# A change to a kernel

A Trainium2 kernel in Tile for eight cores. Each change is traced through the code before it is run; then its result is given, and at the end why.

## The inputs

From the reference program:

~~~python
kernel_name = 'mk_recurrent_d1_jaxref_r8_281d79'
~~~

The reference program's inputs, by name, type and shape, before any split over the cores:

~~~text
L0_attn_x: bfloat16 [16, 256, 128]
L0_attn_Wq: bfloat16 [128, 128]
L0_attn_Aq: bfloat16 [128, 8]
L0_attn_Bq: bfloat16 [8, 128]
L0_attn_Wk: bfloat16 [128, 128]
L0_attn_Ak: bfloat16 [128, 8]
L0_attn_Bk: bfloat16 [8, 128]
L0_attn_Wv: bfloat16 [128, 128]
L0_attn_Av: bfloat16 [128, 8]
L0_attn_Bv: bfloat16 [8, 128]
L0_attn_Wp: bfloat16 [128, 128]
L0_ffn_W1: bfloat16 [8, 128, 512]
L0_ffn_b1: bfloat16 [8, 512]
L0_ffn_W2: bfloat16 [8, 512, 128]
L0_ffn_b2: bfloat16 [8, 128]
L0_ffn_Wr: bfloat16 [128, 8]
L0_ffn_br: bfloat16 [8]
~~~

## The kernel

This version passes the check below.

~~~python
import contextlib
import numpy as np
import ml_dtypes
import concourse.bass as bass
import concourse.tile as tile
from concourse import mybir
from concourse.libnrt import PhysicalAddress, get_dma_mask_from_physical, logical_to_physical_core_id
BF = mybir.dt.bfloat16
F16 = mybir.dt.float16
F32 = mybir.dt.float32
ACTF = mybir.ActivationFunctionType
OP = mybir.AluOpType
AX = mybir.AxisListType
NEG = -1.0e30
MROW = 11
MSC = 64.0
CAP = 128
def input_shard_spec():
    return {"L0_attn_x": (("core_a", "core_b", "hbm"), None, None)}
def _bc(ap, axis, n):
    shape = list(ap.shape)
    shape[axis] = n
    return ap.broadcast_to(shape)
def _consts():
    ident = np.eye(128)
    k = np.arange(32)[:, None]
    c = np.arange(32)[None, :]
    u = np.arange(224)[None, :]
    tri1 = np.where((c > k) | (k == 31), NEG, 0.0)
    win1 = np.where(k == 31, u < 96, (u - 96 == k)).astype(np.float64)
    tri2 = np.where((k > c) | (k == 0), NEG, 0.0)
    win2 = np.where(k == 0, u >= 128, (u - 96 == k)).astype(np.float64)
    mc = np.tile(np.concatenate([tri1, tri2, win1, win2], axis=1), (4, 1))
    jt = np.zeros((128, 256))
    for p in range(128):
        if p % 32 in (8, 9, 10):
            jt[p] = np.arange(256)
        if p % 32 == MROW:
            jt[p] = MSC
    start = 2.0 ** (-(2.0 ** (-(4 - 3))))
    slopes = [np.float32(start * start**i) for i in range(16)]
    al = np.zeros((128, 4), np.float32)
    for g in range(4):
        for r in range(4):
            s = np.float32(slopes[4 * g + r])
            for k in range(3):
                part = np.float32(s.astype(ml_dtypes.bfloat16))
                al[32 * r + 8 + k, g] = -part
                s = np.float32(s - part)
    rank = np.tile(8.0 - np.arange(8), (128, 1))
    base = np.tile(float(CAP) * np.arange(8), (128, 1))
    before = np.arange(128)[:, None] < np.arange(128)[None, :]
    p = np.arange(128)[:, None]
    never = 1e6 * (p % 8 >= 4)
    lo = CAP * (p // 8 * 4 + p % 4) + never
    slot = np.concatenate([p + CAP * np.arange(8), lo, lo + CAP, 0 * p + CAP * np.arange(9)], axis=1)
    return (
        np.concatenate([ident, al, rank, base], axis=1).astype(ml_dtypes.bfloat16),
        np.concatenate([jt, mc, before], axis=1).astype(ml_dtypes.bfloat16),
        np.arange(8 * CAP)[None, :].astype(np.float16),
        slot.astype(np.float32),
    )
def kernel(tc, ins, outs):
    nc = tc.nc
    x_d = ins["L0_attn_x"]
    out = outs[0]
    ca_np, cb_np, ci_np, cs_np = _consts()
    ca_d = nc.inline_tensor(ca_np, name="ca")
    cb_d = nc.inline_tensor(cb_np, name="cb")
    ci_d = nc.inline_tensor(ci_np, name="ci")
    cs_d = nc.inline_tensor(cs_np, name="cs")
    with (
        tc.sbuf_pool(name="s", bufs=1) as s,
        tc.sbuf_pool(name="w", bufs=2) as w,
        tc.psum_pool(name="pa", bufs=2) as pa,
        tc.psum_pool(name="pf", bufs=1) as pf,
        tc.psum_pool(name="pg", bufs=1) as pg,
        tc.psum_pool(name="py", bufs=1) as py,
        tc.psum_pool(name="pm", bufs=1) as pm,
    ):
        x = s.tile([128, 2, 2, 128], BF, name="x")
        ca = s.tile([128, 148], BF, name="ca")
        cb = s.tile([128, 896], BF, name="cb")
        ci = s.tile([128, 8 * CAP], F16, name="ci")
        cs = s.tile([128, 19], F32, name="cs")
        la = s.tile([128, 2, 32], BF, name="la")
        lav = s.tile([128, 32], BF, name="lav")
        lb = s.tile([64, 128], BF, name="lb")
        lbv = s.tile([8, 128], BF, name="lbv")
        wqkv = s.tile([128, 3, 128], BF, name="wqkv")
        wp = s.tile([128, 128], BF, name="wp")
        wr = s.tile([128, 8], BF, name="wr")
        br = s.tile([128, 8], BF, name="br")
        b1 = s.tile([8, 512], BF, name="b1")
        bT = s.tile([128, 8, 4], BF, name="bT")
        nbT = s.tile([128, 8, 4], BF, name="nbT")
        cst = s.tile([128, 128], BF, name="cst")
        nots = s.tile([128, 512], F16, name="nots")
        w1 = s.tile([128, 8, 512], BF, name="w1")
        w2 = s.tile([128, 8, 4, 128], BF, name="w2")
        nc.vector.memset(la[:], 0.0)
        nc.vector.memset(lav[:], 0.0)
        with tc.manual_schedule(engines={mybir.EngineType.SP, mybir.EngineType.Activation}):
            A = [ins["L0_attn_A" + n] for n in "qkv"]
            B = [ins["L0_attn_B" + n] for n in "qkv"]
            W = [ins["L0_attn_W" + n] for n in "qkv"]
            nc.sync.dma_start(out=x[:], in_=x_d[:, :, :].rearrange("b (p c) d -> p b c d", c=2))
            nc.scalar.dma_start(out=ca[:], in_=ca_d[:, :])
            nc.gpsimd.dma_start(out=la[:, 0, 0:8], in_=A[0][:, :])
            nc.sync.dma_start(out=wqkv[:, 0], in_=W[0][:, :])
            nc.scalar.dma_start(out=la[:, 1, 0:8], in_=A[1][:, :])
            nc.sync.dma_start(out=wqkv[:, 1], in_=W[1][:, :])
            nc.scalar.dma_start(out=lav[:, 0:8], in_=A[2][:, :])
            nc.scalar.preload_act_table_set("natural_log_exp_and_others")
            for i in range(3):
                nc.gpsimd.dma_start(out=lb[32 * i : 32 * i + 8, :] if i < 2 else lbv[:], in_=B[i][:, :])
            nc.sync.dma_start(out=wqkv[:, 2], in_=W[2][:, :])
            nc.sync.dma_start(out=wr[:], in_=ins["L0_ffn_Wr"][:, :])
            nc.sync.dma_start(out=cb[:], in_=cb_d[:, :])
            nc.sync.dma_start(out=br[:], in_=_bc(ins["L0_ffn_br"][:].unsqueeze(0), 0, 128))
            nc.sync.dma_start(out=ci[:], in_=_bc(ci_d[:, :], 0, 128))
            nc.sync.dma_start(out=cs[:], in_=cs_d[:, :])
            nc.sync.dma_start(out=wp[:], in_=ins["L0_attn_Wp"][:, :])
            for h in range(2):
                es = slice(4 * h, 4 * h + 4)
                nc.sync.dma_start(out=w1[:, es], in_=ins["L0_ffn_W1"][es].rearrange("e d h -> d e h"))
                nc.sync.dma_start(out=w2[:, es], in_=ins["L0_ffn_W2"][es].rearrange("e (p c) d -> p e c d", c=4))
        ident = ca[:, 0:128]
        alb = ca[:, 128:132]
        rank = ca[:, 132:140]
        base = ca[:, 140:148]
        before = cb[:, 768:896]
        jt = cb[:, 0:256]
        tri = cb[:, 256:320].rearrange("p (m c) -> p m c", m=2)
        win = cb[:, 320:768].rearrange("p (m u) -> p m u", m=2)
        wz = s.tile([128, 512], BF, name="wz")
        ones = s.tile([128, 128], BF, name="ones")
        every = [s.tile([128, 7, 256], BF, name=f"every{b}") for b in range(2)]
        nc.vector.memset(wz[:], 0.0)
        eps = s.tile([128, 1], F32, name="eps")
        nc.vector.memset(eps[:], 1e-5)
        psel = s.tile([128, 16, 32], BF, name="psel")
        nc.vector.memset(psel[:], 0.0)
        nc.vector.memset(ones[:], 1.0)
        nc.vector.memset(every[0][:], 0.0)
        nc.vector.memset(every[1][:, 3:7], 0.0)
        nc.gpsimd.tensor_copy(psel[:, :, 0:8], ident.rearrange("p (h d) -> p h d", d=8))
        psel = psel[:].rearrange("p h d -> p (h d)")
        nm = [s.tile([128, 128], BF, name=f"nm{i}") for i in range(2)]
        v1 = s.tile([128, 4, 16, 9], F16, name="v1")
        pz = py.tile([128, 512], F32, name="pz", tag="y")
        def pre(n):
            for _ in range(n):
                nc.tensor.matmul(pz[:], wz[:, 0:128], wz[:], start=True, stop=True)
        pre(6)
        al = s.tile([128, 4], F32, name="al")
        st = s.tile([128, 4, 6], F32, name="st")
        mv = s.tile([128, 4, 2], F32, name="mv")
        ve = s.tile([128, 4], F32, name="ve")
        rstd = s.tile([128, 4], F32, name="rstd")
        xn = s.tile([128, 4, 128], F16, name="xn")
        xc = x[:].rearrange("p b c d -> p (b c) d")
        aT = s.tile([64, 128], BF, name="aT")
        aTv = s.tile([32, 128], BF, name="aTv")
        xT = s.tile([128, 4, 128], BF, name="xT")
        we = s.tile([128, 3, 128], F16, name="we")
        wqT = s.tile([128, 512], F16, name="wqT")
        wkT = s.tile([128, 512], F16, name="wkT")
        wvT = s.tile([128, 128], F16, name="wvT")
        xnT = s.tile([128, 2, 256], F16, name="xnT")
        xnT2 = xnT[:].rearrange("d b t -> d (b t)")
        wpT = s.tile([128, 128], BF, name="wpT")
        mcs = s.tile([128, 4, 8], F32, name="mcs")
        lgc = s.tile([128, 4, 8], F32, name="lgc")
        rls = s.tile([128, 5, 8], F32, name="rls")
        pavs = s.tile([128, 128], F32, name="pavs")
        lmx = s.tile([128, 4], F32, name="lmx")
        eqm = s.tile([128, 4, 8], F32, name="eqm")
        idx = s.tile([128, 4], BF, name="idx")
        oh = s.tile([128, 4, 8], BF, name="oh")
        pc = s.tile([128, 4, 8], F32, name="pc")
        sid = s.tile([128, 4], F32, name="sid")
        sidh = s.tile([128, 4], F16, name="sidh")
        sidb = s.tile([128, 512], F16, name="sidb")
        flag = s.tile([128, 1], mybir.dt.int32, name="flag")
        qT = [s.tile([128, 2, 256], F16, name=f"qT{g}") for g in range(4)]
        kT = [s.tile([128, 2, 256], F16, name=f"kT{g}") for g in range(4)]
        with tc.manual_schedule(
            engines={mybir.EngineType.PE, mybir.EngineType.DVE, mybir.EngineType.Activation, mybir.EngineType.Pool}
        ):
            for c in range(4):
                nc.vector.bn_stats(st[:, c], xc[:, c])
            for c in range(4):
                nc.vector.bn_aggr(mv[:, c], st[:, c])
            nc.scalar.activation(ve[:], mv[:, :, 1], ACTF.Ln, bias=eps[:])
            nc.scalar.activation(rstd[:], ve[:], ACTF.Exp, scale=-0.5)
            nc.vector.tensor_copy(al[:], alb)
            paT = pf.tile([64, 128], BF, name="paT", tag="f")
            nc.tensor.transpose(paT[:], la[:].rearrange("p n r -> p (n r)"), ident)
            nc.vector.tensor_scalar(aT[:], paT[:], 2.0, None, OP.mult)
            pt = pg.tile([128, 4, 128], BF, name="pt", tag="g")
            for c in range(4):
                nc.tensor.transpose(pt[:, c], xc[:, c], ident)
            nc.scalar.copy(xT[:], pt[:])
            pab = pa.tile([128, 2, 512], F32, name="pab", tag="a")
            pav = pm.tile([128, 192], F32, name="pav", tag="m")
            for i in range(2):
                nc.tensor.matmul(pab[:, i, 0:128], aT[32 * i : 32 * i + 8, :], lb[32 * i : 32 * i + 8, :], start=True, stop=True)
            paTv = pav[0:32, 128:192].bitcast(BF)
            nc.tensor.transpose(paTv, lav[:], ident)
            pre(1)
            nc.vector.tensor_tensor(we[:, 0:2], pab[:, :, 0:128], wqkv[:, 0:2], OP.add)
            pwq = pf.tile([128, 512], F32, name="pwq", tag="f")
            nc.tensor.matmul(pwq[:], we[:, 0], psel, start=True, stop=True)
            pwk = pg.tile([128, 512], F32, name="pwk", tag="g")
            nc.tensor.matmul(pwk[:], we[:, 1], psel, start=True, stop=True)
            prl = pa.tile([128, 2, 512], F32, name="prl", tag="a")
            rl = prl[:, 0, 0:40].rearrange("p (n e) -> p n e", e=8)
            for c in range(4):
                nc.tensor.matmul(rl[:, c], xT[:, c], wr[:], start=True, stop=True)
            nc.tensor.matmul(rl[:, 4], ones[:], wr[:], start=True, stop=True)
            for c in range(4):
                nc.vector.tensor_scalar(xn[:, c], xc[:, c], mv[:, c, 0:1], rstd[:, c : c + 1], OP.subtract, OP.mult)
            ptn0 = py.tile([128, 2, 128], F32, name="ptn0", tag="y")
            for c in range(2):
                nc.tensor.matmul(ptn0[:, c], xn[:, c], ident, start=True, stop=True)
            nc.scalar.activation(wqT[:], pwq[:], ACTF.Copy, scale=1.0 / np.sqrt(8.0))
            nc.vector.tensor_copy(wkT[:], pwk[:])
            for _ in range(2):
                nc.tensor.matmul(prl[:, 1], wz[:, 0:128], wz[:], start=True, stop=True)
            nc.scalar.copy(rls[:], rl)
            nc.scalar.copy(xnT[:, 0].rearrange("d (p c) -> d p c", c=2), ptn0[:].rearrange("d c p -> d p c"))
            nc.scalar.activation(aTv[:], paTv, ACTF.Copy, scale=2.0)
            nc.gpsimd.memset(v1[:], 1.0)
            nc.gpsimd.memset(every[1][:, 0:3], 0.0)
            for i in range(2):
                nc.gpsimd.memset(nm[i][:], 0.0)
            nc.gpsimd.memset(cst[:], 0.0)
            nc.gpsimd.memset(nots[:], 1.0)
            def qproj(g, bank, b0=0, b1=2):
                pq = bank[0].tile([128, 512], F32, name="pq", tag=bank[1])
                n = 256 * (b1 - b0)
                xs = xnT[:, b0:b1].rearrange("d b t -> d (b t)")
                nc.tensor.matmul(pq[:, 0:n], wqT[:, g * 128 : g * 128 + 128], xs, start=True, stop=True)
                nc.scalar.activation(
                    qT[g][:, b0:b1].rearrange("p b t -> p (b t)"), pq[:, 0:n], ACTF.Identity, bias=al[:, g : g + 1]
                )
            def kproj(g, bank, eng=None, b0=0, b1=2):
                pk = bank[0].tile([128, 512], F32, name="pk", tag=bank[1])
                n = 256 * (b1 - b0)
                xs = xnT[:, b0:b1].rearrange("d b t -> d (b t)")
                pkv = pk[:, 0:n].rearrange("p (b t) -> p b t", t=256)
                nc.tensor.matmul(pk[:, 0:n], wkT[:, g * 128 : g * 128 + 128], xs, start=True, stop=eng is not None)
                if eng is not None:
                    eng.tensor_tensor(kT[g][:, b0:b1], pkv, _bc(jt.unsqueeze(1), 1, b1 - b0), OP.add)
                else:
                    nc.tensor.matmul(pk[:, 0:n], ident, _bc(jt.unsqueeze(1), 1, b1 - b0), start=False, stop=True)
                    nc.scalar.copy(kT[g][:, b0:b1], pkv)
            qproj(0, (pf, "f"), 0, 1)
            kproj(0, (pg, "g"), nc.vector, 0, 1)
            ptn1 = py.tile([128, 2, 128], F32, name="ptn1", tag="y")
            for c in range(2):
                nc.tensor.matmul(ptn1[:, c], xn[:, 2 + c], ident, start=True, stop=True)
            nc.tensor.matmul(pav[:, 0:128], aTv[0:8, :], lbv[:], start=True, stop=True)
            nc.scalar.copy(pavs[:], pav[:, 0:128])
            nc.scalar.copy(xnT[:, 1].rearrange("d (p c) -> d p c", c=2), ptn1[:].rearrange("d c p -> d p c"))
            rankb = _bc(rank.unsqueeze(1), 1, 4)
            nc.gpsimd.tensor_tensor(mcs[:], _bc(mv[:, :, 0:1], 2, 8), _bc(rls[:, 4:5], 1, 4), OP.mult)
            nc.gpsimd.tensor_tensor(lgc[:], rls[:, 0:4], mcs[:], OP.subtract)
            nc.gpsimd.tensor_tensor(lgc[:], lgc[:], _bc(rstd[:].unsqueeze(2), 2, 8), OP.mult)
            nc.gpsimd.tensor_tensor(lgc[:], lgc[:], _bc(br[:].unsqueeze(1), 1, 4), OP.add)
            def top():
                nc.vector.tensor_reduce(lmx[:], lgc[:], axis=AX.X, op=OP.max)
            def ranks():
                nc.vector.tensor_tensor(eqm[:], lgc[:], _bc(lmx[:].unsqueeze(2), 2, 8), OP.is_equal)
                nc.vector.tensor_tensor(eqm[:], eqm[:], rankb, OP.mult)
            def first():
                nc.vector.tensor_reduce(idx[:], eqm[:], axis=AX.X, op=OP.max)
            def onehot():
                nc.vector.tensor_tensor(oh[:], rankb, _bc(idx[:].unsqueeze(2), 2, 8), OP.is_equal)
            nc.gpsimd.tensor_tensor(we[:, 2], pavs[:], wqkv[:, 2], OP.add)
        nc.sync.dma_start(out=bT[:], in_=ins["L0_ffn_b1"][:, :].rearrange("e (p c) -> p e c", c=4))
        nc.sync.dma_start(out=b1[:], in_=ins["L0_ffn_b1"][:, :])
        nc.gpsimd.tensor_scalar(nbT[:], bT[:], -1.0, None, OP.mult)
        nc.sync.dma_start(out=cst[32:40], in_=ins["L0_ffn_b2"][:, :])
        sel = s.tile([128, 4, 8 * CAP], F16, name="sel")
        selT = s.tile([128, 8, 512], F16, name="selT")
        xg = s.tile([128, 8 * CAP], F16, name="xg")
        Y = s.tile([128, 8, 128], BF, name="Y")
        yacc = {}
        b1v = b1[:].rearrange("e (p c) -> e p c", c=4)
        def positions():
            pp = pf.tile([128, 5, 8], F32, name="pp", tag="f")
            nc.tensor.matmul(pp[:, 0:4], before, oh[:], start=True, stop=False, skip_group_check=True)
            for k in range(1, 5):
                nc.tensor.matmul(pp[:, k:5], ones[:], oh[:, 0 : 5 - k], start=False, stop=k == 4, skip_group_check=True)
            return pp
        def slots(pp):
            nc.vector.scalar_tensor_tensor(
                pc[:], pp[:, 0:4], CAP - 2.0, _bc(base.unsqueeze(1), 1, 4), OP.min, OP.add
            )
            nc.vector.tensor_reduce(flag[:], pp[:, 4], axis=AX.X, op=OP.max)
            nc.vector.tensor_tensor(pc[:], pc[:], oh[:], OP.mult)
        def slot_ids():
            nc.vector.tensor_reduce(sid[:], pc[:], axis=AX.X, op=OP.add)
            nc.vector.tensor_copy(sidh[:], sid[:])
        def bcast_slots():
            ps = pf.tile([128, 2, 2, 128], F32, name="psid", tag="f")
            for c in range(4):
                nc.tensor.matmul(
                    ps[:, c // 2, c % 2], _bc(sidh[:, c : c + 1], 1, 128), ident, start=True, stop=True
                )
            nc.scalar.copy(sidb[:].rearrange("d (b p c) -> d b c p", b=2, c=2), ps[:])
        def vproj():
            ps = pg.tile([128, 4, 128], F32, name="pv", tag="g")
            for c in range(4):
                nc.tensor.matmul(ps[:, c], xnT2[:, c * 128 : c * 128 + 128], wvT[:], start=True, stop=True)
            nc.scalar.copy(v1[:, :, :, 0:8], ps[:].rearrange("p c (h d) -> p c h d", d=8))
        def select(c, h):
            cols = slice(512 * h, 512 * h + 512)
            nc.vector.tensor_scalar(sel[:, c, cols], ci[:, cols], sid[:, c : c + 1], None, OP.is_equal)
        def selectT(eng, e):
            eng.tensor_scalar(selT[:, e], sidb[:], cs[:, e : e + 1], None, OP.is_equal)
        def absent():
            lt = w.tile([16, 512], F16, name="lt", bufs=1)
            nc.gpsimd.tensor_scalar(lt[:], sidb[0:16], cs[0:16, 8:9], None, OP.is_lt)
            nc.gpsimd.tensor_scalar(nots[0:16], sidb[0:16], cs[0:16, 9:10], None, OP.is_ge)
            nc.gpsimd.tensor_tensor(nots[0:16], nots[0:16], lt[:], OP.add)
        def gather(h, cs_):
            if 0 in cs_:
                yacc["x"] = (pf, py)[h].tile([128, 512], F32, name="pxg", tag="fy"[h])
            ps = yacc["x"]
            cols = slice(512 * h, 512 * h + 512)
            for c in cs_:
                nc.tensor.matmul(ps[:], xn[:, c], sel[:, c, cols], start=c == 0, stop=c == 3)
            if 3 not in cs_:
                return
            nc.scalar.copy(xg[:, cols], ps[:])
        hs = {}
        def up(e):
            ps = pf.tile([128, 4, 128], F32, name="ph", tag="f")
            w1v = w1[:, e].rearrange("d (p c) -> d p c", c=4)
            for c in range(4):
                nc.tensor.matmul(ps[:, c], w1v[:, :, c], xg[:, CAP * e : CAP * e + CAP], start=True, stop=True)
            h = w.tile([128, 4, 128], BF, name="h", bufs=3)
            nc.scalar.copy(h[:, :, CAP - 1], bT[:, e])
            n = CAP - 1
            nc.vector.tensor_tensor(h[:, :, 0:n], ps[:, :, 0:n], _bc(nbT[:, e].unsqueeze(2), 2, n), OP.max)
            hs[e] = h
        def down(e):
            q, i = divmod(e, 4)
            if i == 0:
                yacc["g"] = pg.tile([128, 4, 128], F32, name="pY", tag="g")
            ps = yacc["g"]
            for c in range(4):
                nc.tensor.matmul(ps[:, i], hs[e][:, c], w2[:, e, c], start=c == 0, stop=c == 3)
            if i % 2 == 1:
                nc.scalar.copy(Y[:, e - 1 : e + 1], ps[:, i - 1 : i + 1])
            if i == 3:
                (nc.gpsimd if q else nc.sync).dma_start(
                    out=cst[8 * q : 8 * q + 8], in_=Y[CAP - 2 : CAP, 4 * q : 4 * q + 4],
                )
        def unsort(e):
            if e == 0:
                yacc["y"] = py.tile([128, 512], F32, name="yT", tag="y")
            nc.tensor.matmul(yacc["y"][:], Y[:, e], selT[:, e], start=e == 0, stop=False)
        def consts():
            nc.tensor.matmul(yacc["y"][:], cst[:], nots[:], start=False, stop=True)
        def dense():
            yT = yacc["y"]
            nc.tensor.matmul(yT[:], wz[:, 0:128], wz[:], start=True, stop=False, skip_group_check=True)
            with tc.For_i(0, 8) as e:
                ge = w.tile([128, 512], F16, name="ge", bufs=1)
                xm = w.tile([128, 512], F16, name="xm", bufs=1)
                lo, hi = cs[:, bass.ds(e + 10, 1)], cs[:, bass.ds(e + 11, 1)]
                nc.vector.tensor_scalar(ge[:], sidb[:], lo, None, OP.is_ge)
                nc.vector.scalar_tensor_tensor(ge[:], sidb[:], hi, ge[:], OP.is_lt, OP.mult)
                nc.vector.tensor_tensor(xm[:], ge[:], xnT2, OP.mult)
                w1v = w1[:, bass.ds(e, 1)].rearrange("d o (p c) -> d (o p) c", c=4)
                for c in range(4):
                    ps = pf.tile([128, 512], F32, name="phd", tag="f")
                    nc.tensor.matmul(ps[:], w1v[:, :, c], xm[:], start=True, stop=False)
                    nc.tensor.matmul(ps[:], b1v[:, :, c], _bc(ident[0:8, bass.ds(e, 1)], 1, 512), start=False, stop=True)
                    h = w.tile([128, 512], BF, name="hd", bufs=2)
                    nc.scalar.activation(h[:], ps[:], ACTF.Relu)
                    w2v = w2[:, bass.ds(e, 1), c].rearrange("d o p -> d (o p)")
                    nc.tensor.matmul(yT[:], w2v, h[:], start=False, stop=False, skip_group_check=True)
            nc.vector.memset(cst[0:16], 0.0)
            warm(12, pf)
        mx = [s.tile([128, 4, 4, 3], F32, name=f"mx{b}") for b in range(2)]
        def rows(n):
            b, m = divmod(n, 8)
            return b, m // 2, (m % 2) ^ (m // 4)
        def masks(S, k, r, m):
            rg = slice(32 * r, 32 * r + 32)
            for blk in range(4):
                dg = S[:, k].rearrange("p (n c) -> p n c", c=128)[:, 0:4:2, 32 * blk : 32 * blk + 32]
                yield dg, win[rg, m, 96 - 32 * blk : 224 - 32 * blk], _bc(tri[rg, m : m + 1], 1, 2)
        def s1(n):
            b, g, rr = rows(n)
            S = pa.tile([128, 2, 512], F32, name="S", tag="a")
            ops = []
            for k in range(2):
                r = 2 * rr + k
                q = qT[g][32 * r : 32 * r + MROW, b]
                kk = kT[g][32 * r : 32 * r + MROW, b]
                ops.append([
                    (S[:, k, 128:384], q[:, 128:256], kk[:, 0:256]),
                    (S[:, k, 0:128], q[:, 0:128], kk[:, 0:128]),
                    *masks(S, k, r, 0),
                ])
            return S, ops
        def emit(lists):
            for t, step in enumerate(zip(*lists)):
                for dst, lh, rh in step:
                    nc.tensor.matmul(dst, lh, rh, start=t == 0, stop=t == len(lists[0]) - 1, skip_group_check=True)
        def rowmax(n, S):
            b, g, rr = rows(n)
            nc.vector.tensor_reduce(
                mx[b][:, g, 2 * rr : 2 * rr + 2, :],
                S[:, :, 0:384].rearrange("p k (n c) -> p k n c", c=128),
                axis=AX.X,
                op=OP.max,
            )
        def fold(n):
            b, g, rr = rows(n)
            m = mx[b][:, g, 2 * rr : 2 * rr + 2]
            t = nm[n % 2][:].rearrange("p (r c) -> p r c", c=32)[:, 2 * rr : 2 * rr + 2]
            nc.vector.tensor_copy(t[:, :, 0], m[:, :, 0])
            nc.vector.tensor_tensor(t[:, :, 1], m[:, :, 1], m[:, :, 2], OP.max)
        mts = {}
        NDMA = 13
        N = 16
        sel2 = s.tile([128, 2], F16, name="sel2")
        for r in range(4):
            nc.gpsimd.tensor_scalar(
                sel2[32 * r : 32 * r + 32], ident[32 * r : 32 * r + 32, 32 * r : 32 * r + 2], MSC, None, OP.mult
            )
        def fold_b(n):
            b, g, rr = rows(n)
            if "m" not in yacc:
                yacc["m"] = pm.tile([128, 512], F32, name="mall", tag="m")
            if n == N - 1:
                yacc["t"] = pf.tile([128, 128], BF, name="pmT", tag="f")
            else:
                yacc["t"] = yacc["m"][:, 384:448].bitcast(BF)
            nc.tensor.transpose(yacc["t"][:], nm[n % 2][:], ident)
        def fold_c(n):
            b, g, rr = rows(n)
            ps = yacc["t"][:]
            mt = w.tile([128, 128], F16, name="mT", bufs=4)
            nc.scalar.activation(mt[:], ps, ACTF.Copy, scale=-1.0 / MSC)
            if n < NDMA:
                p0 = 64 * rr
                for q in range(2):
                    nc.sync.dma_start(
                        out=qT[g][p0 + MROW : p0 + MROW + 33 : 32, b, 128 * q : 128 * q + 128],
                        in_=mt[p0 + q : p0 + q + 33 : 32, :],
                    )
            else:
                mts[n] = mt
        o = s.tile([128, 2, 2, 128], BF, name="o")
        oT = s.tile([128, 2, 256], BF, name="oT")
        pend = {}
        po = {}
        def s2(n):
            b, g, rr = rows(n)
            S = pa.tile([128, 2, 512], F32, name="S", tag="a")
            hi = MROW + 1 if n < NDMA else MROW
            ops = []
            for k in range(2):
                r = 2 * rr + k
                q = qT[g][32 * r : 32 * r + hi, b]
                kk = kT[g][32 * r : 32 * r + hi, b]
                ops.append([
                    (S[:, k, 0:256], kk[:, 0:128], q[:, 0:256]),
                    (S[:, k, 256:384], kk[:, 128:256], q[:, 128:256]),
                    *masks(S, k, r, 1),
                ])
                if n >= NDMA:
                    rg = slice(32 * r, 32 * r + 32)
                    ops[-1] += [
                        (S[:, k, 0:128], _bc(sel2[rg, 0:1], 1, 128), mts[n][rg]),
                        (S[:, k, 128:384], _bc(sel2[rg, 1:2], 1, 128), _bc(mts[n][rg].unsqueeze(1), 1, 2)),
                    ]
            return S, ops
        def probs(n, S):
            P = w.tile([128, 2, 384], F16, name="P", bufs=3)
            nc.scalar.activation(P[:], S[:, :, 0:384], ACTF.Exp)
            pend[n] = P
        def pv(n):
            b, g, rr = rows(n)
            P = pend.pop(n)
            if n % 8 == 0:
                bank = pg.tile([128, 288], F32, name="po1", tag="g") if b else yacc["m"]
                po[b] = bank[:, 0:288].rearrange("p (q h d) -> p q h d", q=2, h=16)
            p = po[b]
            for k in range(2):
                hh = 4 * g + 2 * rr + k
                nc.tensor.matmul(p[:, 0, hh], P[:, k, 0:128], v1[:, 2 * b, hh], start=True, stop=True, skip_group_check=True)
                nc.tensor.matmul(p[:, 1, hh], P[:, k, 128:256], v1[:, 2 * b, hh], start=True, stop=False, skip_group_check=True)
                nc.tensor.matmul(p[:, 1, hh], P[:, k, 256:384], v1[:, 2 * b + 1, hh], start=False, stop=True, skip_group_check=True)
        def norm(b, h0, h1):
            p = po[b][:, :, h0:h1]
            rc = w.tile([128, 2, 16], F32, name="rc")
            r = rc[:, :, 0 : h1 - h0]
            nc.vector.reciprocal(r, p[:, :, :, 8])
            nc.vector.tensor_tensor(
                o[:, b].rearrange("p q (h d) -> p q h d", d=8)[:, :, h0:h1],
                p[:, :, :, 0:8],
                _bc(r.unsqueeze(3), 3, 8),
                OP.mult,
            )
        def norm_b(b):
            pt = pf.tile([128, 2, 128], BF, name="poT", tag="f")
            for qb in range(2):
                nc.tensor.transpose(pt[:, qb], o[:, b, qb], ident)
            nc.vector.tensor_copy(oT[:, b], pt[:].rearrange("d q t -> d (q t)"))
        th = s.tile([128, 512], F32, name="th")
        gT = s.tile([128, 2, 256], BF, name="gT")
        gt = s.tile([128, 2, 2, 128], BF, name="gt")
        def gate():
            yT = yacc["y"]
            nc.scalar.activation(th[:], yT[:], ACTF.Tanh, scale=0.5)
            nc.vector.scalar_tensor_tensor(gT[:].rearrange("d b t -> d (b t)"), th[:], 1.0, yT[:], OP.add, OP.mult)
        def gate_b():
            pt = py.tile([128, 2, 2, 128], BF, name="pgt", tag="y")
            for b in range(2):
                gv = gT[:, b].rearrange("d (p c) -> d p c", c=2)
                for c in range(2):
                    nc.tensor.transpose(pt[:, b, c], gv[:, :, c], ident)
            nc.vector.tensor_copy(gt[:], pt[:])
        res = s.tile([128, 2, 2, 128], BF, name="res")
        def final(b):
            ps = pf.tile([128, 2, 128], F32, name="pao", tag="f")
            ov = oT[:, b].rearrange("d (p c) -> d p c", c=2)
            for c in range(2):
                nc.tensor.matmul(ps[:, c], ov[:, :, c], wpT[:], start=True, stop=True)
            t = w.tile([128, 2, 128], BF, name="t")
            nc.vector.tensor_tensor(t[:], ps[:], gt[:, b], OP.mult)
            nc.vector.tensor_tensor(res[:, b], t[:], x[:, b], OP.add)
        def send(cc, b):
            for arm in tc.SwitchCoreId([mybir.EngineType.Pool], n=256):
                base = arm.logical - arm.logical % 8
                rank_ = arm.logical % 8
                phys0 = logical_to_physical_core_id(base, arm.node_id_4) % 128
                if rank_ == 0:
                    inc = 0
                    for r in range(1, 8):
                        ph = logical_to_physical_core_id(base + r, arm.node_id_4) % 128
                        inc += bin(get_dma_mask_from_physical(ph, phys0)).count("1")
                    if b == 0:
                        cc.wait_entry_barrier(synchronizes=[e[:] for e in every])
                    cc.wait_inc(cc.sems[b], inc, acquire=[every[b][:]])
                else:
                    me = int(arm) % 128
                    pa0 = PhysicalAddress.from_phys(phys0)
                    cc.remote_dma(
                        every[b][:, rank_ - 1],
                        res[:, b].rearrange("p c d -> p (c d)"),
                        remote_sem=cc.sems[b],
                        pid=pa0.pnc,
                        routing_id=pa0.rid,
                        dma_engine_mask=get_dma_mask_from_physical(me, phys0),
                    )
        SK = 4
        def warm(n, pool=None):
            tag = "y" if pool is None else "f" if pool is pf else "m"
            pz = (pool or py).tile([128, 512], F32, name="pzw", tag=tag)
            for _ in range(n):
                nc.tensor.matmul(pz[:], wz[:, 0:128], wz[:], start=True, stop=True)
        UNSORT = {8: (0,), 9: (1,), 10: (2,), 11: (3,), 12: (4,), 13: (5,), 14: (6, 7)}
        ENG = {mybir.EngineType.PE, mybir.EngineType.DVE, mybir.EngineType.Activation, mybir.EngineType.Pool}
        with tc.collective(replica_groups=[list(range(8))], shared_outs=[e[:] for e in every], sems=2) as cc:
            with contextlib.ExitStack() as part:
                part.enter_context(tc.manual_schedule(engines=ENG))
                for i in range(N):
                    j = i - SK
                    if i == 1:
                        Sa = S_1
                    else:
                        Sa, ops = s1(i)
                        Sb = None
                        if j >= 0:
                            Sb, ops2 = s2(j)
                            ops = ops + ops2
                        emit(ops)
                    if i == 0:
                        S_1, ops = s1(1)
                        emit(ops)
                        qproj(1, (py, "y"), 0, 1)
                        kproj(1, (pg, "g"), None, 0, 1)
                        nc.scalar.preload_act_table_set("exp_and_others")
                    if i == 2:
                        pp = positions()
                    rowmax(i, Sa)
                    if 5 <= i < 13:
                        up(i - 5)
                    if j >= 0:
                        probs(j, Sb)
                    if j >= 1 and i != 13:
                        for n in (8, 9) if i == 14 else (j - 1,):
                            pv(n)
                    if i >= 1:
                        fold_b(i - 1)
                    if i == 0:
                        top()
                    if i == 1:
                        first()
                    if i == 2:
                        slots(pp)
                        slot_ids()
                        select(0, 0)
                    if i == 3:
                        select(2, 0)
                    fold(i)
                    if i == 0:
                        ranks()
                    if i == 1:
                        onehot()
                    if i >= 1:
                        fold_c(i - 1)
                    if i == 1:
                        qproj(0, (py, "y"), 1, 2)
                        kproj(0, (pg, "g"), None, 1, 2)
                        pwv = py.tile([128, 512], F32, name="pwv", tag="y")
                        nc.tensor.matmul(pwv[:, 0:128], we[:, 2], ident, start=True, stop=True)
                        pwp = pwv[:, 128:192].bitcast(BF)
                        nc.tensor.transpose(pwp, wp[:], ident)
                        nc.scalar.copy(wvT[:], pwv[:, 0:128])
                        nc.scalar.activation(wpT[:], pwp, ACTF.Copy, scale=0.5)
                    if i == 2:
                        select(1, 0)
                        qproj(2, (py, "y"))
                        kproj(2, (pg, "g"))
                    if i == 3:
                        select(3, 0)
                        bcast_slots()
                        qproj(3, (py, "y"))
                        kproj(3, (pg, "g"))
                        for e in range(8):
                            selectT(nc.gpsimd, e)
                        absent()
                    if i == 4:
                        gather(0, (0, 1, 2, 3))
                        vproj()
                        select(0, 1)
                        select(1, 1)
                    if i == 5:
                        qproj(1, (py, "y"), 1, 2)
                        kproj(1, (pg, "g"), None, 1, 2)
                        select(2, 1)
                    if i == 6:
                        select(3, 1)
                    if 5 <= i < 8:
                        gather(1, ((0, 1), (2,), (3,))[i - 5])
                    if i == 8:
                        over = nc.values_load(flag[0:1, 0:1])
                    for e in UNSORT.get(i, ()):
                        unsort(e)
                    if 6 <= i < 14:
                        down(i - 6)
                    if i == 14:
                        part.close()
                        with tc.If(over >= CAP - 1):
                            dense()
                        part.enter_context(tc.manual_schedule(engines=ENG))
                    if i == 15:
                        consts()
                        warm(1, pf)
                        norm(0, 0, 16)
                        gate()
                for n in range(12, N):
                    Sn, ops = s2(n)
                    emit(ops)
                    if n == 12:
                        fold_b(15)
                    probs(n, Sn)
                    if n == 12:
                        fold_c(15)
                    if n == 13:
                        pv(11)
                        norm(1, 0, 8)
                    if n == 14:
                        norm_b(0)
                        pv(12)
                gate_b()
                pv(13)
                final(0)
                pv(14)
                warm(2, pm)
                pv(15)
                norm(1, 8, 16)
                norm_b(1)
                final(1)
            for b in range(2):
                send(cc, b)
        orow = out[:, :, :].rearrange("b (p c) d -> p b (c d)", c=2)
        nc.sync.dma_start(out=orow[:, 0:1], in_=res[:, 0:1].rearrange("p b c d -> p b (c d)"))
        nc.sync.dma_start(out=orow[:, 2:16:2], in_=every[0][:])
        nc.scalar.dma_start(out=orow[:, 1:2], in_=res[:, 1:2].rearrange("p b c d -> p b (c d)"))
        nc.scalar.dma_start(out=orow[:, 3:9:2], in_=every[1][:, 0:3])
        nc.sync.dma_start(out=orow[:, 9:16:2], in_=every[1][:, 3:7])
~~~

## The check

Each version is built for the chip and then run in the instruction-level simulator with its race detector on. The run must end, and the outputs must be finite and agree with the reference within bounds. A version can fail by a data race, a semaphore race, a deadlock, NaN or inf, wrong values, a read of memory that it has not written, or a refusal by the build. The simulator fills memory that was never written with NaN and refuses most reads of bytes that still belong to an earlier tile. Tile gives a tile its slot at its first write; tiles of one tag take their slots in the order in which the code first writes them, while other ready work may be reordered; a deadlock over slots is found when the kernel is built. The race detector takes semaphore waits and drains, with what follows from them, as order. Queue order serves between TensorE's matmuls and transposes, except in the row-tile case below; on another engine it does not order a compute instruction's write after an earlier compute instruction's read, whatever the distance. It also counts as data races, when nothing orders them, two engines on one PSUM bank and 32-partition quadrant, reads included; two matmuls from different row tiles of one tiling mode into one bank and quadrant; and two Pool instructions in which different Q7 cores both read or both write the same 16 partitions, the cores being counted from each operand's start partition. A wait on an engine's compute instruction covers its earlier compute instructions. Most reads of SBUF or PSUM bytes last written under another tensor's name are refused, padding included.

## Change 1, to the kernel above

~~~diff
--- before.py
+++ after.py
@@ -201,35 +201,32 @@
             pt = pg.tile([128, 4, 128], BF, name="pt", tag="g")
             for c in range(4):
                 nc.tensor.transpose(pt[:, c], xc[:, c], ident)
-            nc.scalar.copy(xT[:], pt[:])
+            nc.scalar.preload_act_table_set("exp_and_others")
             pab = pa.tile([128, 2, 512], F32, name="pab", tag="a")
-            pav = pm.tile([128, 192], F32, name="pav", tag="m")
+            pav = py.tile([128, 192], F32, name="pav", tag="y")
             for i in range(2):
                 nc.tensor.matmul(pab[:, i, 0:128], aT[32 * i : 32 * i + 8, :], lb[32 * i : 32 * i + 8, :], start=True, stop=True)
             paTv = pav[0:32, 128:192].bitcast(BF)
             nc.tensor.transpose(paTv, lav[:], ident)
-            pre(1)
+            prl = pa.tile([128, 2, 512], F32, name="prl", tag="a")
+            nc.tensor.matmul(prl[:, 1], wz[:, 0:128], wz[:], start=True, stop=True)
             nc.vector.tensor_tensor(we[:, 0:2], pab[:, :, 0:128], wqkv[:, 0:2], OP.add)
             pwq = pf.tile([128, 512], F32, name="pwq", tag="f")
             nc.tensor.matmul(pwq[:], we[:, 0], psel, start=True, stop=True)
-            pwk = pg.tile([128, 512], F32, name="pwk", tag="g")
+            pwk = pm.tile([128, 512], F32, name="pwk", tag="m")
             nc.tensor.matmul(pwk[:], we[:, 1], psel, start=True, stop=True)
-            prl = pa.tile([128, 2, 512], F32, name="prl", tag="a")
             rl = prl[:, 0, 0:40].rearrange("p (n e) -> p n e", e=8)
             for c in range(4):
-                nc.tensor.matmul(rl[:, c], xT[:, c], wr[:], start=True, stop=True)
-            nc.tensor.matmul(rl[:, 4], ones[:], wr[:], start=True, stop=True)
-            for c in range(4):
                 nc.vector.tensor_scalar(xn[:, c], xc[:, c], mv[:, c, 0:1], rstd[:, c : c + 1], OP.subtract, OP.mult)
-            ptn0 = py.tile([128, 2, 128], F32, name="ptn0", tag="y")
+            ptn0 = pf.tile([128, 2, 128], F32, name="ptn0", tag="f")
             for c in range(2):
                 nc.tensor.matmul(ptn0[:, c], xn[:, c], ident, start=True, stop=True)
             nc.scalar.activation(wqT[:], pwq[:], ACTF.Copy, scale=1.0 / np.sqrt(8.0))
             nc.vector.tensor_copy(wkT[:], pwk[:])
             for _ in range(2):
                 nc.tensor.matmul(prl[:, 1], wz[:, 0:128], wz[:], start=True, stop=True)
-            nc.scalar.copy(rls[:], rl)
             nc.scalar.copy(xnT[:, 0].rearrange("d (p c) -> d p c", c=2), ptn0[:].rearrange("d c p -> d p c"))
+            nc.scalar.copy(xT[:], pt[:])
             nc.scalar.activation(aTv[:], paTv, ACTF.Copy, scale=2.0)
             nc.gpsimd.memset(v1[:], 1.0)
             nc.gpsimd.memset(every[1][:, 0:3], 0.0)
@@ -257,12 +254,16 @@
                     nc.tensor.matmul(pk[:, 0:n], ident, _bc(jt.unsqueeze(1), 1, b1 - b0), start=False, stop=True)
                     nc.scalar.copy(kT[g][:, b0:b1], pkv)
             qproj(0, (pf, "f"), 0, 1)
-            kproj(0, (pg, "g"), nc.vector, 0, 1)
+            kproj(0, (pm, "m"), nc.vector, 0, 1)
+            nc.tensor.matmul(pav[:, 0:128], aTv[0:8, :], lbv[:], start=True, stop=True)
+            for c in range(4):
+                nc.tensor.matmul(rl[:, c], xT[:, c], wr[:], start=True, stop=True)
+            nc.tensor.matmul(rl[:, 4], ones[:], wr[:], start=True, stop=True)
+            nc.scalar.copy(rls[:], rl)
+            nc.scalar.copy(pavs[:], pav[:, 0:128])
             ptn1 = py.tile([128, 2, 128], F32, name="ptn1", tag="y")
             for c in range(2):
                 nc.tensor.matmul(ptn1[:, c], xn[:, 2 + c], ident, start=True, stop=True)
-            nc.tensor.matmul(pav[:, 0:128], aTv[0:8, :], lbv[:], start=True, stop=True)
-            nc.scalar.copy(pavs[:], pav[:, 0:128])
             nc.scalar.copy(xnT[:, 1].rearrange("d (p c) -> d p c", c=2), ptn1[:].rearrange("d c p -> d p c"))
             rankb = _bc(rank.unsqueeze(1), 1, 4)
             nc.gpsimd.tensor_tensor(mcs[:], _bc(mv[:, :, 0:1], 2, 8), _bc(rls[:, 4:5], 1, 4), OP.mult)
@@ -590,51 +591,45 @@
                         emit(ops)
                         qproj(1, (py, "y"), 0, 1)
                         kproj(1, (pg, "g"), None, 0, 1)
-                        nc.scalar.preload_act_table_set("exp_and_others")
-                    if i == 2:
-                        pp = positions()
                     rowmax(i, Sa)
                     if 5 <= i < 13:
                         up(i - 5)
                     if j >= 0:
                         probs(j, Sb)
-                    if j >= 1 and i != 13:
-                        for n in (8, 9) if i == 14 else (j - 1,):
+                    if j >= 2 and i != 13:
+                        for n in {6: (0, 1), 14: (8, 9)}.get(i, (j - 1,)):
                             pv(n)
                     if i >= 1:
                         fold_b(i - 1)
+                    if i == 1 or i == 2:
+                        qproj(i - 1, (py, "y"), 1, 2)
+                        kproj(i - 1, (pg, "g"), None, 1, 2)
+                    if i == 2:
+                        pp = positions()
                     if i == 0:
                         top()
                     if i == 1:
                         first()
                     if i == 2:
                         slots(pp)
-                        slot_ids()
-                        select(0, 0)
-                    if i == 3:
-                        select(2, 0)
                     fold(i)
                     if i == 0:
                         ranks()
                     if i == 1:
                         onehot()
+                    if i == 2:
+                        slot_ids()
+                        select(0, 0)
+                        select(1, 0)
+                    if i == 3:
+                        select(2, 0)
+                        select(3, 0)
                     if i >= 1:
                         fold_c(i - 1)
-                    if i == 1:
-                        qproj(0, (py, "y"), 1, 2)
-                        kproj(0, (pg, "g"), None, 1, 2)
-                        pwv = py.tile([128, 512], F32, name="pwv", tag="y")
-                        nc.tensor.matmul(pwv[:, 0:128], we[:, 2], ident, start=True, stop=True)
-                        pwp = pwv[:, 128:192].bitcast(BF)
-                        nc.tensor.transpose(pwp, wp[:], ident)
-                        nc.scalar.copy(wvT[:], pwv[:, 0:128])
-                        nc.scalar.activation(wpT[:], pwp, ACTF.Copy, scale=0.5)
                     if i == 2:
-                        select(1, 0)
                         qproj(2, (py, "y"))
                         kproj(2, (pg, "g"))
                     if i == 3:
-                        select(3, 0)
                         bcast_slots()
                         qproj(3, (py, "y"))
                         kproj(3, (pg, "g"))
@@ -643,12 +638,16 @@
                         absent()
                     if i == 4:
                         gather(0, (0, 1, 2, 3))
-                        vproj()
                         select(0, 1)
                         select(1, 1)
+                        pwv = py.tile([128, 512], F32, name="pwv", tag="y")
+                        nc.tensor.matmul(pwv[:, 0:128], we[:, 2], ident, start=True, stop=True)
+                        pwp = pwv[:, 128:192].bitcast(BF)
+                        nc.tensor.transpose(pwp, wp[:], ident)
+                        nc.scalar.copy(wvT[:], pwv[:, 0:128])
+                        nc.scalar.activation(wpT[:], pwp, ACTF.Copy, scale=0.5)
                     if i == 5:
-                        qproj(1, (py, "y"), 1, 2)
-                        kproj(1, (pg, "g"), None, 1, 2)
+                        vproj()
                         select(2, 1)
                     if i == 6:
                         select(3, 1)
~~~

### Trace

1. Hunks in order.
- Front end: the `xT` copy moves below the `xnT[:, 0]` copy; the table preload moves up, after the Exp for `rstd`; `pav` goes from tag m to y; `pre(1)` becomes one dummy matmul into `prl[:, 1]`, with `prl` allocated earlier (tag a); `pwk` goes from g to m; `ptn0` goes from y to f; the five `rl` matmuls and the `rls` copy leave this place.
- After the first projections: `kproj(0)` uses m; the `pav` matmul, `rl` matmuls, `rls` and `pavs` copies now stand before `ptn1`.
- Loop head: preload removed; `pv` starts at i=6 with `(0, 1)`; second halves of `qproj`/`kproj` for g=0,1 go to i=1,2; `positions()` follows them; `slot_ids` and the selects move below `fold`.
- Loop tail: the `pwv` block moves from i=1 to i=4, `vproj()` from i=4 to i=5.

2. Bank budget. Tag a holds two tiles of two banks, and f, g, y, m hold one bank each: 4+4 = 8. No tile grew past a bank, so space closes here.

3. Tag y: `pz`, `pav`, `ptn1`, then the `pq` of `qproj(1, ...)`. `pz` is last written by `pre(6)`, and the removed `pre(1)` was its only later use. If it had stayed after `pav`'s first write, there would be a cycle; the diff removes it. `pav` is last read by `nc.scalar.copy(pavs[:], pav[:, 0:128])`, written before `ptn1`. `ptn1` is read by the `xnT[:, 1]` copy before i=0. Closed.

4. Inside `pav`: the transpose writes `pav[0:32, 128:192]`, ScalarE reads it into `aTv`, and the matmul writes columns 0:128 of the same bank. Could PE write while ScalarE reads? The matmul's stationary operand is `aTv[0:8, :]`, so it waits for that read. Its `start=True` clears bits and not data, as the Trainium skill says on PSUM. `pavs` reads only the 128 columns just written. The K=8 matmul shares the bank with 128-row instructions only, and waits on ScalarE separate it from the transpose. Closed.

5. Tag f: `paT`, `pwq`, `ptn0`, `pq`. Here is an inversion: `nc.tensor.matmul(ptn0[:, c], xn[:, c], ident, ...)` stands before `nc.scalar.activation(wqT[:], pwq[:], ...)`, the last reader of `pwq`. Does the one slot of f deadlock? `ptn0`'s first write stalls PE until `pwq` is released. The release needs the `wqT` activation on ScalarE. ScalarE's earlier work is Ln, Exp and the preload, which need only `mv` and `eps`. The activation needs the `pwq` matmul, which is earlier on PE, and that one needs `we[:, 0:2]` (DVE, from `pab`) and `psel` (Pool). None waits on `ptn0` or on anything behind it on PE. The DVE `xn` lines need `rstd`, which is already past. The graph is acyclic provided the order is kept per engine. A scheduler placing instructions strictly in one global order could not do this; the rule that other ready work may be reordered speaks for the per-engine reading. Some doubt stays.

6. Rest of f: `ptn0` is read by the `xnT[:, 0]` copy, before `qproj(0)` writes `pq`; `pq` is read by its own activation; `pp` comes at i=2, read in `slots`; `psid` at i=3; `pxg` at i=4; `ph` from i=5. Each last read precedes the next first write.

7. Tag g: `pt`, then `pk` of `kproj(1, ...)` at i=0. `pt` is now released by the `xT` copy, which follows the `xnT[:, 0]` copy and precedes i=0. On PE no g tile lies in between, since `pwk` and the first `pk` moved to m. Later: `pk`(0) at i=1, `pk`(1) and `pk`(2) at i=2, `pk`(3) at i=3, `pv` at i=5, `pY` at i=6. Closed.

8. Tag m: `pwk` is read by `wkT` before `kproj(0, (pm, "m"), ...)`; that `pk` is read by the DVE add into `kT[0]`. `mall` first comes in `fold_b(0)` at i=1. In order.

9. Tag a: `pab`, `prl`, S(0), S(1). `prl`'s first write comes before `pab` is read, but there are two slots. S(0) takes `pab`'s after the `we` add; S(1) waits for `rls`, which is earlier in the code. The `prl[:, 1]` dummies are a whole 512-column bank away from `rl`. All 40 columns of `rl` are written by five matmuls before `rls` reads them, and `xT` is written before they run.

10. Activation table. After the moved preload the functions are Copy, Identity, Exp and Tanh. Is a Ln left behind it? The only Ln is `ve`, before it. The Trainium skill puts exp and tanh in `exp_and_others` and copy and identity in every set. Closed.

11. Pool reads: `mcs` reads `rls` and `we[:, 2]` reads `pavs`; both copies still precede in code, so the dependencies are recorded as read-after-write. Pool's own order is unchanged.

12. i=0: `lgc` feeds `top`, `ranks`. i=1: `fold_b(0)`; then `qproj(0, ..., 1, 2)`, which reads `xnT[:, 1]`, already written; then `first`, `fold(1)`, `onehot`, `fold_c(0)`. The row DMA writes `qT[0]` at b=0, while the projection writes b=1, so no row-11 value is overwritten. i=2: `qproj(1)` writes `qT[1]` b=1; `s1(2)` reads b=0. The first b=1 row DMA, n=8, is at i=9. Closed.

13. `positions()` at i=2 reads `oh` from i=1. DVE then does `slots`, `fold(2)`, `slot_ids`, `select(0,0)`, `select(1,0)`; i=3 does c=2,3; `gather(0)` at i=4 reads all four. `sidh` is written at i=2 and read by `bcast_slots` at i=3. Closed.

14. `wvT`: written at i=4, read by `vproj` at i=5, which writes `v1`; the first `pv` is at i=6. Would any `pv` at i=5 read the memset ones? At i=5, j=1 fails `j >= 2`. The `pwv` tile in y follows `pq`(3) and is released by the `wvT` and `wpT` copies before `pxg` takes y at i=5. `wpT` is needed only in `final`.

15. `P` has three slots. i=4 makes P0, i=5 P1, i=6 P2 and then `pv(0)`, `pv(1)`; i=7 makes P3 in P0's slot and runs `pv(2)`. Middle, i=12: P8, `pv(7)`. i=13: P9, no `pv`. i=14: P10, then 8 and 9; i=15: P11, `pv(10)`. All n appear once, with at most three alive. `pv(0)` finds `yacc["m"]`, set at i=1, so `po[0]` exists. `norm(0, 0, 16)` at i=15 follows `pv(7)`.

16. Bank m shared by `pv` writes and `fold_b` transposes read by ScalarE: one tile, so its same-bank pairs are serialized. A start-false matmul directly follows its start-true partner in `pv`, so no transpose clears bits between them.

17. Forecast. No certain fault emerged. The riskiest new access is `ptn0`'s first write into f ahead of `pwq`'s reader in code; it closes on `nc.scalar.activation(wqT[:], pwq[:], ...)`, which depends only on earlier PE work. If anything fails, it would be a slot deadlock at that line. A pass is expected.

Verdict before the run: it passes the check (chance of passing: 85 in 100).

### Result

The version passed the check.

## Why change 1 passed

A near version deadlocked:

~~~text
concourse.bass_interp.DeadlockException: Deadlock detected!
Tile pav_244 (needed by I-247, InstMatmult from kernel.py::210) is waiting for a slot of tag 'y' of pool 'py' (bufs=1); all of that tag's slots are held by pz_178.
If the tiles on a line above must be live at the same time, raise bufs= for their tag or give some of them another tag.
Core 0, ins I-248, InstMatmult from kernel.py::154 deadlocked waiting for instruction I-247, InstMatmult from kernel.py::210 to start in instruction I-248
Core 0, ins I-251, InstMatmult from kernel.py::214 deadlocked waiting for instruction I-248, InstMatmult from kernel.py::154 to start in instruction I-251
[cut]
~~~

From that version to this one:

~~~diff
--- before.py
+++ after.py
@@ -209,5 +209,6 @@
             paTv = pav[0:32, 128:192].bitcast(BF)
             nc.tensor.transpose(paTv, lav[:], ident)
-            pre(1)
+            prl = pa.tile([128, 2, 512], F32, name="prl", tag="a")
+            nc.tensor.matmul(prl[:, 1], wz[:, 0:128], wz[:], start=True, stop=True)
             nc.vector.tensor_tensor(we[:, 0:2], pab[:, :, 0:128], wqkv[:, 0:2], OP.add)
             pwq = pf.tile([128, 512], F32, name="pwq", tag="f")
@@ -215,5 +216,4 @@
             pwk = pm.tile([128, 512], F32, name="pwk", tag="m")
             nc.tensor.matmul(pwk[:], we[:, 1], psel, start=True, stop=True)
-            prl = pa.tile([128, 2, 512], F32, name="prl", tag="a")
             rl = prl[:, 0, 0:40].rearrange("p (n e) -> p n e", e=8)
             for c in range(4):
~~~

The easiest place to break was pool `py`, tag `y`, whose single slot now serves `pz`, `pav` and `ptn1`. The message shows a tile waiting for a slot of its tag; with `bufs=1` there is one slot, and its holder keeps it until its last access.

In the near version `pre(1)` stood after `nc.tensor.transpose(paTv, lav[:], ident)`. `pre` writes `pz`, so `pz` had an access later in the code than `pav`'s first matmul. The message says `pav_244` waits for tag `y`, held by `pz_178`; I-248, the matmul in `pre`, waits for I-247, the matmul that needs `pav`. `pav` needs `pz` released, and `pz`'s last writer stands behind `pav`'s matmul: a cycle.

The passing version puts `nc.tensor.matmul(prl[:, 1], wz[:, 0:128], wz[:], start=True, stop=True)` there instead. Then `pre(6)` holds the last use of `pz`, long before `pav`. The replacement writes the second buffer of tag `a`, free beside `pab`, so it waits for no later instruction.

In the kernel before the change `pre(1)` was harmless because `pav` lived in `pm`, tag `m`; `ptn0`, the next `y` tile, came after it.

The other inversion, `ptn0` taking tag `f` before `pwq`'s reader in code, built: that reader is on ScalarE and needs only earlier TensorE work.

On a chip. No chip run of this version is shown, and a pass in the simulator leaves that open.

The trace in hindsight. The forecast was right. Step 3 decided it: it named the removed `pre(1)` and the cycle that keeping it would make, which the near version's message confirms. The result settles the doubt in step 5 about `ptn0` written before `pwq` is read, a step that leaned on a guess about reordering. Step 9 stands when recounted: `pab` and `prl` are two tiles in two slots. Step 15's count was rechecked: at i=14, P8, P9, P10 are alive, three in three slots. Step 10 is false in its list "Copy, Identity, Exp and Tanh": `dense()` also runs `ACTF.Relu` after the preload. The Trainium skill (ScalarE: Activation LUTs) puts relu in every table set, so the conclusion holds.

To carry over. When a tile moves to a single-buffer tag, list every use of the tag's earlier holder, helper calls such as `pre(1)` included, and check that none stands after the new tile's first write on the same engine's queue.
